# A change to a kernel

A Trainium2 kernel in raw Bass. Each change is traced through the code before it is run; then its result is given, and at the end why.

## The inputs

The reference program's inputs, by name, type and shape:

~~~text
dense_ctx: float32 [2048, 16]
ids: int32 [2048, 27]
tbl_0: float32 [12500, 128]
tbl_1: float32 [1250, 128]
tbl_2: float32 [1250, 128]
tbl_3: float32 [12500, 128]
tbl_4: float32 [12500, 128]
tbl_5: float32 [1250, 128]
tbl_6: float32 [1250, 128]
tbl_7: float32 [1000, 128]
tbl_8: float32 [1000, 128]
tbl_9: float32 [12500, 128]
tbl_10: float32 [125000, 128]
tbl_11: float32 [1250, 128]
tbl_12: float32 [12500, 128]
tbl_13: float32 [12500, 128]
tbl_14: float32 [12500, 128]
tbl_15: float32 [12500, 128]
tbl_16: float32 [1000, 128]
tbl_17: float32 [1000, 128]
tbl_18: float32 [1000, 128]
tbl_19: float32 [1000, 128]
tbl_20: float32 [1250, 128]
tbl_21: float32 [1000, 128]
tbl_22: float32 [1000, 128]
tbl_23: float32 [1250, 128]
tbl_24: float32 [1000, 128]
tbl_25: float32 [1250, 128]
tbl_26: float32 [1000, 128]
W_top1: float32 [367, 512]
b_top1: float32 [512]
W_top2: float32 [512, 256]
b_top2: float32 [256]
W_top3: float32 [256, 1]
~~~

## The kernel

This version passes the check below. Lines that stand in the diff are not repeated here, as marked.

~~~python
import concourse.bass as bass
from concourse import mybir
from contextlib import ExitStack
VOCAB = [12500, 1250, 1250, 12500, 12500, 1250, 1250, 1000, 1000, 12500, 125000, 1250, 12500, 12500,
         12500, 12500, 1000, 1000, 1000, 1000, 1250, 1000, 1000, 1250, 1000, 1250, 1000]
F = len(VOCAB)
D = 128
SAMPLES = 2048
DENSE = 16
H1, H2 = 512, 256
P = 128
BLOCK = 256
# ... lines 13 to 28 stand in the diff
FILL = 16
GBANKS = BLOCK // (QUADS * FILL)
RING = (F - 1) // 2
WRAPPED = F + RING
ZCHUNKS = 3
AROWS = F // ZCHUNKS
ZROWS = AROWS * RING
DROWS = [0, 5, 11]
DFROM = [0, 0, 5]
# ... lines 38 to 51 stand in the diff
    with ctx:
        def sb(name, shape, dt):
            return ctx.enter_context(nc.sbuf_tensor(name, shape, dt))
        def pb(name):
            return ctx.enter_context(nc.psum_tensor(name, [P, 512], f32))
        def sem(name):
# ... lines 58 to 104 stand in the diff
        picked_copied = sem("picked_copied")
        turned = sem("turned")
        turned_copied = sem("turned_copied")
# ... lines 108 to 181 stand in the diff
            sp.wait_ge(y_stored, 16)
        @block.gpsimd
        def _(pool):
            pool.iota(row_int[:], pattern=[[1, CHUNKS]], base=0, channel_multiplier=CHUNKS)\
                .then_inc(rows_counted, 1)
            pool.memset(ident[:], 0.0).then_inc(ident_zeroed, 1)
            pool.wait_ge(ident_zeroed, 1)
            pool.affine_select(out=ident[:], in_=ident[:], compare_op=ALU.not_equal, fill=1.0, base=0,
                               pattern=[[-1, P]], channel_multiplier=1).then_inc(ident_made, 1)
            def step(b, p, u):
                pool.wait_ge(idx_in[p], (u + 1) * 16)
                pool.sem_inc(gathers_begun, 1)
                for h in range(HALVES):
                    for g in range(NG):
                        pool.indirect_dma_start(
                            emb[:, p, h, g], None, tables[GATHERED[g]],
                            bass.IndirectOffsetOnAxis(idx[:, p, h, g:g + 1], 0),
                        ).then_inc(gathered[p][h][g // GROUP], 16)
# ... lines 200 to 409 stand in the diff
    import concourse.bacc as _bacc
    from concourse import mybir as _mybir
    from concourse.bass_utils import run_bass_kernel_spmd as _run
    nc = _bacc.Bacc("TRN2", target_bir_lowering=False, num_devices=1)
    given = {n: _np.asarray(a) for n, a in inputs.items()}
# ... lines 415 to 421 stand in the diff
        "w1_dense": given["W_top1"][F * (F - 1) // 2:],
        "b1": given["b_top1"], "w2": given["W_top2"], "b2": given["b_top2"], "w3": given["W_top3"],
    }
    laid |= {f"tbl_{f}": given[f"tbl_{f}"] for f in range(F)}
    arrays, ap = {}, {}
    for name, a in laid.items():
        a = _np.ascontiguousarray(a)
        arrays[f"in_{name}"] = a
        ap[name] = nc.dram_tensor(f"in_{name}", a.shape, _mybir.dt.from_np(a.dtype), kind="ExternalInput").ap()
    out = nc.dram_tensor("out_y", (P, BLOCKS * HALVES), _mybir.dt.float32, kind="ExternalOutput").ap()
    dlrm_tower(nc, ap["ids_g"], ap["ids_p"], [ap[f"tbl_{f}"] for f in range(F)], ap["dense_t"],
               ap["w1_pairs"], ap["w1_dense"], ap["b1"], ap["w2"], ap["b2"], ap["w3"], out)
    y = _run(nc, [arrays], core_ids=[0]).results[0]["out_y"]
    y = y.reshape(QUADS // HALVES, HALVES, HSPAN, BLOCKS, HALVES).transpose(3, 1, 4, 0, 2)
    return _np.ascontiguousarray(y.reshape(SAMPLES, 1))
~~~

## The check

Each version is built for the chip and then run in the instruction-level simulator with its race detector on. The run must end, and the outputs must be finite and agree with the reference within bounds. A version can fail by a data race, a semaphore race, a deadlock, NaN or inf, wrong values, a read of memory that it has not written, or a refusal by the build. The simulator fills memory that was never written with NaN and refuses most reads of bytes that still belong to an earlier tile.

## Change 1, to the kernel above

~~~diff
--- before.py
+++ after.py
@@ -13,16 +13,17 @@
 BLOCKS = SAMPLES // BLOCK
 HALVES = BLOCK // P
 CHUNKS = 8
-PICKED = [f for f in range(F) if VOCAB[f] == 1000][:7]
+PICKED = [f for f in range(F) if VOCAB[f] == 1000][:9]
 GATHERED = [f for f in range(F) if f not in PICKED]
 ROWS = 1000 // CHUNKS
 PLACES = GATHERED + PICKED
 NG, NP = len(GATHERED), len(PICKED)
-PARTS = 3
-GROUP = 4
+ROWS_T = F + NP
+GROUP = 3
 GROUPS = NG // GROUP
 TBANKS = HALVES * GROUPS
 PBANKS = (NP + 1) // 2
+ONEHOTS = 4
 QUADS = 4
 SPAN = BLOCK // QUADS
 HSPAN = P // QUADS
@@ -38,14 +39,18 @@
 N1, N2 = H1 // P, H2 // P
 def pair_rows():
     rows = []
-    for a in range(F):
+    for c in range(ZCHUNKS):
         for k in range(1, RING + 1):
-            i, j = PLACES[a], PLACES[(a + k) % F]
-            i, j = max(i, j), min(i, j)
-            rows.append(i * (i - 1) // 2 + j)
+            for a in range(c * AROWS, (c + 1) * AROWS):
+                i, j = PLACES[a], PLACES[(a + k) % F]
+                i, j = max(i, j), min(i, j)
+                rows.append(i * (i - 1) // 2 + j)
     return rows
+def row_of(place, p):
+    return NP + place if p else F - 1 - place
 def dlrm_tower(nc, ids_g, ids_p, tables, dense_t, w1_pairs, w1_dense, b1, w2, b2, w3, out):
-    f32, bf16, i32, f16 = mybir.dt.float32, mybir.dt.bfloat16, mybir.dt.int32, mybir.dt.float16
+    f32, f32r = mybir.dt.float32, mybir.dt.float32r
+    i32, f16 = mybir.dt.int32, mybir.dt.float16
     ALU = mybir.AluOpType
     ACT = mybir.ActivationFunctionType
     ctx = ExitStack()
@@ -58,47 +63,51 @@
             return ctx.enter_context(nc.semaphore(name))
         idx = sb("idx", [P, 2, HALVES, NG], i32)
         emb = sb("emb", [P, 2, HALVES, NG, D], f32)
-        emb_t = sb("emb_t", [P, 2, F, BLOCK], f32)
-        parts = sb("parts", [ROWS, NP, PARTS, CHUNKS, D], bf16)
-        stage = sb("stage", [ROWS, 2, CHUNKS * D], f32)
-        rest = sb("rest", [ROWS, CHUNKS * D], f32)
-        ids_wide = sb("ids_wide", [ROWS, NP, BLOCK], i32)
-        ids_half = sb("ids_half", [ROWS, NP, BLOCK], f16)
+        emb_t = sb("emb_t", [P, ROWS_T, BLOCK], f32)
+        parts = sb("parts", [ROWS, NP, 2, CHUNKS, D], f32r)
+        ids_wide = sb("ids_wide", [ROWS, 2, 2 * BLOCK], i32)
+        ids_half = sb("ids_half", [ROWS, 2, 2 * BLOCK], f16)
         row_int = sb("row_int", [P, CHUNKS], i32)
         row_no = sb("row_no", [P, CHUNKS], f32)
-        onehot = sb("onehot", [ROWS, 4, 2, 2 * BLOCK], bf16)
+        onehot = sb("onehot", [ROWS, ONEHOTS, 2 * BLOCK], f32r)
         ident = sb("ident", [P, P], f32)
         gram = sb("gram", [P, F, SPAN], f32)
-        z = sb("z", [P, 2, ZCHUNKS, BLOCK], f32)
-        w1_sb = sb("w1_sb", [P, ZCHUNKS, H1], f32)
-        w2_sb = sb("w2_sb", [P, N1, H2], f32)
+        z = sb("z", [P, ZCHUNKS, BLOCK], f32)
+        z_parts = sb("z_parts", [P, 2, ZCHUNKS, BLOCK], f32r)
+        w1_parts = sb("w1_parts", [P, 2, ZCHUNKS, H1], f32r)
+        w2_parts = sb("w2_parts", [P, 2, N1, H2], f32r)
         w3_sb = sb("w3_sb", [P, N2], f32)
         b1_sb = sb("b1_sb", [P, N1], f32)
         b2_sb = sb("b2_sb", [P, N2], f32)
-        hid1 = sb("hid1", [P, N1, BLOCK], f32)
-        hid2 = sb("hid2", [P, N2, BLOCK], f32)
+        hid = sb("hid", [P, 2, BLOCK], f32)
+        hid1_parts = sb("hid1_parts", [P, 2, N1, BLOCK], f32r)
         y_sb = sb("y_sb", [P, BLOCKS, HALVES], f32)
+        stage = emb_t[0:ROWS, NP:F].rearrange("p f s -> p (f s)")
+        STAGES = (F - NP) * BLOCK // (CHUNKS * D)
+        w1_stage = emb_t[:, F:ROWS_T].rearrange("p f s -> p (f s)")
+        w2_stage = gram[:].rearrange("p f s -> p (f s)")
         gram_dram = nc.dram_tensor("gram_dram", (2, QUADS, 32, WRAPPED, SPAN), f32, kind="Internal").ap()
         p_turn = [pb(f"p_turn{i}") for i in range(2)]
         p_pick = [pb(f"p_pick{i}") for i in range(2)]
         p_gram = [pb(f"p_gram{i}") for i in range(2)]
         p_mlp = [pb(f"p_mlp{i}") for i in range(2)]
-        table_in = [sem(f"table_in{i}") for i in range(2)]
+        table_in = [sem(f"table_in{i}") for i in range(STAGES)]
         weights_in = sem("weights_in")
         idx_in = [sem(f"idx_in{i}") for i in range(2)]
-        wide_in = sem("wide_in")
+        wide_in = [sem(f"wide_in{i}") for i in range(2)]
         gathers_begun = sem("gathers_begun")
         gathered = [[[sem(f"gathered{p}{h}{g}") for g in range(GROUPS)] for h in range(HALVES)]
                     for p in range(2)]
+        z_in = sem("z_in")
         ident_zeroed = sem("ident_zeroed")
         ident_made = sem("ident_made")
         rows_counted = sem("rows_counted")
         rows_known = sem("rows_known")
         gram_zeroed = sem("gram_zeroed")
-        part_high = sem("part_high")
-        part_rest = sem("part_rest")
-        part_mid = sem("part_mid")
+        table_high = sem("table_high")
         table_split = sem("table_split")
+        weight_high = sem("weight_high")
+        weight_split = sem("weight_split")
         ids_halved = sem("ids_halved")
         onehot_made = sem("onehot_made")
         onehot_used = sem("onehot_used")
@@ -108,74 +117,109 @@
         gram_done = sem("gram_done")
         gram_copied = sem("gram_copied")
         gram_stored = sem("gram_stored")
-        z_in = [sem(f"z_in{i}") for i in range(2)]
+        z_high = sem("z_high")
+        z_split = sem("z_split")
         sum1_done = sem("sum1_done")
-        hid1_ready = sem("hid1_ready")
+        hid1_out = sem("hid1_out")
+        hid1_high = sem("hid1_high")
+        hid1_split = sem("hid1_split")
         sum2_done = sem("sum2_done")
-        hid2_ready = sem("hid2_ready")
+        hid2_out = sem("hid2_out")
         y_done = sem("y_done")
         y_copied = sem("y_copied")
         y_stored = sem("y_stored")
         WEIGHT_LOADS = ZCHUNKS + 2 + 4
+        WEIGHT_PIECES = ZCHUNKS + 1
         Z_LOADS = ZCHUNKS * QUADS + 2
+        ZK = [ZROWS + d for d in DROWS]
+        def before(b, p, u):
+            return b - 1, 1 - p, (u + p - 1)
+        def after(b, p, u):
+            return b + 1, 1 - p, (u + p)
+        def embeddings(p, place, n, sample, samples):
+            step = row_of(1, p) - row_of(0, p)
+            return bass.AP(emb_t, row_of(place, p) * BLOCK + sample,
+                           [[ROWS_T * BLOCK, P], [step * BLOCK, n]] + ([[1, samples]] if samples > 1 else []))
+        def is_(b, n):
+            return isinstance(b, int) and b == n
         def blocks(eng, step):
             step(0, 0, 0)
             with eng.Fori(0, BLOCKS // 2 - 1) as i:
                 step(i * 2 + 1, 1, i)
                 step(i * 2 + 2, 0, i + 1)
             step(BLOCKS - 1, 1, BLOCKS // 2 - 1)
+        def tables_of(w):
+            return range(2 * w, min(2 * w + 2, NP))
         block = ctx.enter_context(nc.Block())
         @block.sync
         def _(sp):
             def load_idx(b, p):
                 sp.dma_start(idx[:, p], ids_g[bass.ds(b, 1)].rearrange("o p h g -> (o p) h g"))\
                     .then_inc(idx_in[p], 16)
-            def load_wide(b):
-                sp.dma_start(ids_wide[:], ids_p[bass.ds(b, 1)].rearrange("o n s -> o (n s)")
-                             .broadcast_to([ROWS, NP * BLOCK]))\
-                    .then_inc(wide_in, 16)
+            def load_wide(b, p, w):
+                n = len(tables_of(w))
+                sp.dma_start(ids_wide[:, (p + w) % 2, 0:n * BLOCK],
+                             ids_p[bass.ds(b, 1), 2 * w:2 * w + n].rearrange("o n s -> o (n s)")
+                             .broadcast_to([ROWS, n * BLOCK])).then_inc(wide_in[(p + w) % 2], 16)
+            def load_table(n):
+                if n >= STAGES:
+                    sp.wait_ge(table_split, n - STAGES + 1)
+                sp.dma_start(stage[:, n % STAGES * CHUNKS * D:(n % STAGES + 1) * CHUNKS * D],
+                             tables[PICKED[n]].rearrange("(p c) d -> p (c d)", c=CHUNKS))\
+                    .then_inc(table_in[n % STAGES], 16)
             load_idx(0, 0)
-            load_wide(0)
-            for n in range(NP):
-                if n >= 2:
-                    sp.wait_ge(part_high, n - 1)
-                    sp.wait_ge(part_rest, n - 1)
-                sp.dma_start(stage[:, n % 2], tables[PICKED[n]].rearrange("(p c) d -> p (c d)", c=CHUNKS))\
-                    .then_inc(table_in[n % 2], 16)
+            for w in range(PBANKS):
+                if w >= 2:
+                    sp.wait_ge(ids_halved, w - 1)
+                load_wide(0, 0, w)
+                for n in tables_of(w):
+                    load_table(n)
             for c in range(ZCHUNKS):
-                sp.dma_start(w1_sb[0:ZROWS, c], w1_pairs[c * ZROWS:(c + 1) * ZROWS, :]).then_inc(weights_in, 16)
+                sp.dma_start(w1_stage[0:ZROWS, c * H1:(c + 1) * H1], w1_pairs[c * ZROWS:(c + 1) * ZROWS, :])\
+                    .then_inc(weights_in, 16)
                 if DROWS[c]:
-                    sp.dma_start(w1_sb[ZROWS:ZROWS + DROWS[c], c], w1_dense[DFROM[c]:DFROM[c] + DROWS[c], :])\
-                        .then_inc(weights_in, 16)
-            sp.dma_start(w2_sb[:], w2.rearrange("(k p) n -> p k n", p=P)).then_inc(weights_in, 16)
+                    sp.dma_start(w1_stage[ZROWS:ZK[c], c * H1:(c + 1) * H1],
+                                 w1_dense[DFROM[c]:DFROM[c] + DROWS[c], :]).then_inc(weights_in, 16)
+            sp.dma_start(w2_stage[:, 0:N1 * H2].rearrange("p (k n) -> p k n", k=N1),
+                         w2.rearrange("(k p) n -> p k n", p=P)).then_inc(weights_in, 16)
             with nc.allow_non_contiguous_dma(reason="small vectors, one value per partition"):
                 sp.dma_start(w3_sb[:], w3.rearrange("(k p) o -> p (k o)", p=P)).then_inc(weights_in, 16)
                 sp.dma_start(b1_sb[:], b1.rearrange("(k p) -> p k", p=P)).then_inc(weights_in, 16)
                 sp.dma_start(b2_sb[:], b2.rearrange("(k p) -> p k", p=P)).then_inc(weights_in, 16)
+            for w in range(2):
+                sp.wait_ge(ids_halved, PBANKS + w - 1)
+                load_wide(1, 1, w)
             def step(b, p, u):
-                last = isinstance(b, int) and b == BLOCKS - 1
-                if not last:
-                    if not isinstance(b, int):
+                if not is_(b, BLOCKS - 1):
+                    if not is_(b, 0):
                         sp.wait_ge(turned, b * TBANKS)
                     load_idx(b + 1, 1 - p)
-                    sp.wait_ge(ids_halved, b + 1)
-                    load_wide(b + 1)
+                    for w in range(2, PBANKS + 2):
+                        sp.wait_ge(ids_halved, (b + 1) * PBANKS + (w - 1))
+                        if w < PBANKS:
+                            load_wide(b + 1, 1 - p, w)
+                        else:
+                            load_wide(b + 2, p, w - PBANKS)
                 sp.wait_ge(gram_copied, (b + 1) * GBANKS)
                 rows = gram_dram[p].rearrange("q a b s -> (q a) b s")
                 sp.dma_start(rows[:, 0:F], gram[:]).then_inc(gram_stored, 16)
                 sp.dma_start(rows[:, F:WRAPPED], gram[:, 0:RING]).then_inc(gram_stored, 16)
                 sp.wait_ge(gram_stored, (b + 1) * 32)
+                if not is_(b, 0):
+                    sp.wait_ge(z_split, b * ZCHUNKS)
                 for c in range(ZCHUNKS):
                     for q in range(QUADS):
+                        a = c * AROWS
+                        at = a if p else F - 1 - a
+                        step = WRAPPED if p else -WRAPPED
                         pairs = bass.AP(gram_dram.tensor,
-                                        ((p * QUADS + q) * 32 + c * AROWS) * WRAPPED * SPAN
-                                        + (c * AROWS + 1) * SPAN,
-                                        [[(WRAPPED + 1) * SPAN, AROWS], [SPAN, RING], [1, SPAN]])
-                        sp.dma_start(z[0:ZROWS, p, c, q * SPAN:(q + 1) * SPAN], pairs).then_inc(z_in[p], 16)
+                                        (((p * QUADS + q) * 32 + at) * WRAPPED + a + 1) * SPAN,
+                                        [[SPAN, RING], [(step + 1) * SPAN, AROWS], [1, SPAN]])
+                        sp.dma_start(z[0:ZROWS, c, q * SPAN:(q + 1) * SPAN], pairs).then_inc(z_in, 16)
                     if DROWS[c]:
-                        sp.dma_start(z[ZROWS:ZROWS + DROWS[c], p, c],
+                        sp.dma_start(z[ZROWS:ZK[c], c],
                                      dense_t[DFROM[c]:DFROM[c] + DROWS[c], bass.ds(b, 1), :]
-                                     .rearrange("d o s -> d (o s)")).then_inc(z_in[p], 16)
+                                     .rearrange("d o s -> d (o s)")).then_inc(z_in, 16)
             blocks(sp, step)
             sp.wait_ge(y_copied, BLOCKS + 1)
             sp.dma_start(out, y_sb[:].rearrange("p b h -> p (b h)")).then_inc(y_stored, 16)
@@ -200,210 +244,280 @@
             blocks(pool, step)
         @block.tensor
         def _(pe):
-            def turn(b, p, u):
-                for h in range(HALVES):
-                    for g in range(GROUPS):
-                        r = h * GROUPS + g
-                        pe.wait_ge(gathered[p][h][g], (u + 1) * (16 * GROUP))
-                        if not (isinstance(b, int) and b == 0 and r < 2):
-                            pe.wait_ge(turned_copied, b * TBANKS + (r - 1))
-                        for k in range(GROUP):
-                            last = pe.transpose(p_turn[r % 2][:, k * P:(k + 1) * P],
-                                                emb[:, p, h, g * GROUP + k], ident[:])
-                        last.then_inc(turned, 1)
-            def grams(b, p):
-                pe.wait_ge(turned_copied, (b + 1) * TBANKS)
-                pe.wait_ge(picked_copied, (b + 1) * PBANKS)
-                for v in range(GBANKS):
-                    h, from_ = v // (HSPAN // FILL), v % (HSPAN // FILL) * FILL
-                    if not (isinstance(b, int) and b == 0 and v < 2):
+            def turn(b, p, u, h):
+                for g in range(GROUPS):
+                    r = h * GROUPS + g
+                    pe.wait_ge(gathered[p][h][g], (u + 1) * (16 * GROUP))
+                    if not (is_(b, 0) and r < 2):
+                        pe.wait_ge(turned_copied, b * TBANKS + (r - 1))
+                    for k in range(GROUP):
+                        last = pe.transpose(p_turn[r % 2][:, k * P:(k + 1) * P],
+                                            emb[:, p, h, g * GROUP + k], ident[:])
+                    last.then_inc(turned, 1)
+            def grams(b, p, h):
+                pe.wait_ge(turned_copied, b * TBANKS + (h + 1) * GROUPS)
+                if h == 0:
+                    pe.wait_ge(picked_copied, (b + 1) * PBANKS)
+                for part in range(HSPAN // FILL):
+                    v = h * (HSPAN // FILL) + part
+                    if not (is_(b, 0) and v < 2):
                         pe.wait_ge(gram_copied, b * GBANKS + (v - 1))
                     for k in range(FILL):
                         for q in range(QUADS):
-                            s = h * P + q * HSPAN + from_ + k
-                            e = emb_t[:, p, :, s]
+                            s = h * P + q * HSPAN + part * FILL + k
+                            e = emb_t[:, 0 if p == 0 else NP:F if p == 0 else ROWS_T, s]
                             last = pe.matmul(p_gram[v % 2][32 * q:32 * q + F, k * F:(k + 1) * F],
                                              e, e, start=True, stop=True)
                     last.then_inc(gram_done, 1)
-            def pick(b, w, ints):
-                pair = range(2 * w, min(2 * w + 2, NP))
-                if ints:
-                    pe.wait_ge(table_split, pair[-1] + 1)
-                if not (ints and w < 2):
+            def pick(b, p, u, w):
+                if is_(b, 0):
+                    pe.wait_ge(table_split, tables_of(w)[-1] + 1)
+                if not (is_(b, 0) and w < 2):
                     pe.wait_ge(picked_copied, b * PBANKS + (w - 1))
-                for k in range(4):
-                    pe.wait_ge(onehot_made, b * (4 * PBANKS) + (4 * w + k + 1))
-                    for c in range(2):
-                        for n in pair:
-                            cols = slice((n % 2) * BLOCK, (n % 2 + 1) * BLOCK)
-                            for part in range(PARTS):
-                                first = k == 0 and c == 0 and part == 0
-                                last = pe.matmul(p_pick[w % 2][:, cols], parts[:, n, part, 2 * k + c],
-                                                 onehot[:, k, c, cols], start=first and n == pair[0],
-                                                 stop=k == 3 and c == 1 and part == PARTS - 1,
-                                                 skip_group_check=True)
-                    if k < 3:
-                        last.then_inc(onehot_used, 1)
-                last.then_inc(onehot_used, 1)
+                for c in range(CHUNKS):
+                    pe.wait_ge(onehot_made, b * (CHUNKS * PBANKS) + (CHUNKS * w + c + 1))
+                    for n in tables_of(w):
+                        cols = slice(n % 2 * BLOCK, (n % 2 + 1) * BLOCK)
+                        for part in range(2):
+                            last = pe.matmul(p_pick[(p + w) % 2][:, cols], parts[:, n, part, c],
+                                             onehot[:, c % ONEHOTS, cols],
+                                             start=c == 0 and part == 0 and n % 2 == 0,
+                                             stop=c == CHUNKS - 1 and part == 1, skip_group_check=True)
+                    last.then_inc(onehot_used, 1)
             def layer1(b, p, u):
-                pe.wait_ge(z_in[p], (u + 1) * (16 * Z_LOADS))
+                pe.wait_ge(z_split, (b + 1) * ZCHUNKS)
                 for n in range(N1):
-                    if n < 2:
+                    if n == 0:
                         pe.wait_ge(y_copied, b + 1)
-                    else:
-                        pe.wait_ge(hid1_ready, b * N1 + (n - 1))
+                    elif n >= 2:
+                        pe.wait_ge(hid1_out, b * N1 + (n - 1))
                     for c in range(ZCHUNKS):
-                        k = ZROWS + DROWS[c]
-                        last = pe.matmul(p_mlp[n % 2][:, 0:BLOCK], w1_sb[0:k, c, n * P:(n + 1) * P],
-                                         z[0:k, p, c], start=c == 0, stop=c == ZCHUNKS - 1)
+                        for wp, zp in ((0, 0), (0, 1), (1, 0)):
+                            last = pe.matmul(p_mlp[n % 2][:, 0:BLOCK],
+                                             w1_parts[0:ZK[c], wp, c, n * P:(n + 1) * P],
+                                             z_parts[0:ZK[c], zp, c], start=c == 0 and wp == zp == 0,
+                                             stop=c == ZCHUNKS - 1 and wp == 1)
                     last.then_inc(sum1_done, 1)
             def layer2(b):
-                pe.wait_ge(hid1_ready, (b + 1) * N1)
+                pe.wait_ge(hid1_split, (b + 1) * N1)
                 for m in range(N2):
                     for n in range(N1):
-                        last = pe.matmul(p_mlp[m][:, 0:BLOCK], w2_sb[:, n, m * P:(m + 1) * P],
-                                         hid1[:, n], start=n == 0, stop=n == N1 - 1)
+                        for wp, hp in ((0, 0), (0, 1), (1, 0)):
+                            last = pe.matmul(p_mlp[m][:, 0:BLOCK], w2_parts[:, wp, n, m * P:(m + 1) * P],
+                                             hid1_parts[:, hp, n], start=n == 0 and wp == hp == 0,
+                                             stop=n == N1 - 1 and wp == 1)
                     last.then_inc(sum2_done, 1)
             def layer3(b):
-                pe.wait_ge(hid2_ready, (b + 1) * N2)
+                pe.wait_ge(hid2_out, (b + 1) * N2)
                 for s in range(HALVES):
                     for m in range(N2):
-                        last = pe.matmul(p_mlp[0][:, s:s + 1], hid2[:, m, s * P:(s + 1) * P],
+                        last = pe.matmul(p_mlp[0][:, s:s + 1], hid[:, m, s * P:(s + 1) * P],
                                          w3_sb[:, m:m + 1], start=m == 0, stop=m == N2 - 1)
                 last.then_inc(y_done, 1)
             def step(b, p, u):
-                whole = isinstance(b, int)
-                turn(b, p, u)
-                grams(b, p)
-                later = not (whole and b == 0)
-                more = not (whole and b == BLOCKS - 1)
-                before = u - 1 + p if not whole else (b - 1) // 2
-                if later:
-                    layer1(b - 1, 1 - p, before)
-                if more:
-                    pick(b + 1, 0, False)
-                    pick(b + 1, 1, False)
-                if later:
-                    layer2(b - 1)
-                if more:
-                    pick(b + 1, 2, False)
-                    pick(b + 1, 3, False)
-                if later:
-                    layer3(b - 1)
+                nxt, old = after(b, p, u), before(b, p, u)
+                more, has_old = not is_(b, BLOCKS - 1), not is_(b, 0)
+                turn(b, p, u, 0)
+                grams(b, p, 0)
+                if more:
+                    pick(*nxt, 0)
+                if has_old:
+                    layer1(*old)
+                if more:
+                    pick(*nxt, 1)
+                if has_old:
+                    layer2(old[0])
+                if more:
+                    pick(*nxt, 2)
+                if has_old:
+                    layer3(old[0])
+                if more:
+                    pick(*nxt, 3)
+                turn(b, p, u, 1)
+                if more:
+                    pick(*nxt, 4)
+                grams(b, p, 1)
             pe.wait_ge(ident_made, 1)
             pe.wait_ge(gram_zeroed, 1)
             for w in range(PBANKS):
-                pick(0, w, True)
-            pe.wait_ge(weights_in, 16 * WEIGHT_LOADS)
+                pick(0, 0, 0, w)
+            pe.wait_ge(weight_split, WEIGHT_PIECES)
             blocks(pe, step)
-            layer1(BLOCKS - 1, 1, BLOCKS // 2 - 1)
+            layer1(BLOCKS - 1, 1, 0)
             layer2(BLOCKS - 1)
             layer3(BLOCKS - 1)
         @block.scalar
         def _(act):
-            def high(n):
-                act.wait_ge(table_in[n % 2], 16 * (n // 2 + 1))
-                act.activation(parts[:, n, 0].rearrange("p c d -> p (c d)"), stage[:, n % 2], ACT.Copy)\
-                    .then_inc(part_high, 1)
-            def mid(n):
-                act.wait_ge(part_rest, n + 1)
-                act.activation(parts[:, n, 1].rearrange("p c d -> p (c d)"), rest[:], ACT.Copy)\
-                    .then_inc(part_mid, 1)
-            for n in range(NP):
-                high(n)
-                mid(n)
+            def halve_ids(b, p, u, w):
+                cols = slice(0, len(tables_of(w)) * BLOCK)
+                s = (p + w) % 2
+                act.wait_ge(wide_in[s], u * (16 * PBANKS) + 16 * ((PBANKS * p + w) // 2 + 1))
+                act.activation(ids_half[:, s, cols], ids_wide[:, s, cols], ACT.Copy).then_inc(ids_halved, 1)
+            def copy_picked(b, p, w):
+                n = tables_of(w)
+                act.wait_ge(onehot_used, b * (CHUNKS * PBANKS) + CHUNKS * (w + 1))
+                act.activation(embeddings(p, NG + n[0], len(n), 0, BLOCK),
+                               p_pick[(p + w) % 2][:, 0:len(n) * BLOCK].rearrange("p (n s) -> p n s", s=BLOCK),
+                               ACT.Copy).then_inc(picked_copied, 1)
+            def copy_turned(b, p, h):
+                for g in range(GROUPS):
+                    r = h * GROUPS + g
+                    act.wait_ge(turned, b * TBANKS + (r + 1))
+                    act.activation(embeddings(p, g * GROUP, GROUP, h * P, P),
+                                   p_turn[r % 2][:, 0:GROUP * P].rearrange("p (k s) -> p k s", k=GROUP),
+                                   ACT.Copy).then_inc(turned_copied, 1)
+            def copy_gram(b, p, h):
+                for part in range(HSPAN // FILL):
+                    v = h * (HSPAN // FILL) + part
+                    act.wait_ge(gram_done, b * GBANKS + (v + 1))
+                    if v == 0 and not is_(b, 0):
+                        act.wait_ge(gram_stored, b * 32)
+                    columns = bass.AP(gram, (0 if p else F - 1) * SPAN + v * FILL,
+                                      [[F * SPAN, P], [SPAN if p else -SPAN, F], [1, FILL]])
+                    act.activation(columns, p_gram[v % 2][:, 0:FILL * F].rearrange("p (k f) -> p f k", f=F),
+                                   ACT.Copy)\
+                        .then_inc(gram_copied, 1)
+            def high_of_z(b):
+                act.wait_ge(z_in, (b + 1) * (16 * Z_LOADS))
+                for c in range(ZCHUNKS):
+                    act.activation(z_parts[0:ZK[c], 0, c], z[0:ZK[c], c], ACT.Copy).then_inc(z_high, 1)
             def layer1_out(b):
                 for n in range(N1):
                     act.wait_ge(sum1_done, b * N1 + (n + 1))
-                    act.activation(hid1[:, n], p_mlp[n % 2][:, 0:BLOCK], ACT.Relu, bias=b1_sb[:, n:n + 1])\
-                        .then_inc(hid1_ready, 1)
+                    if n >= 2:
+                        act.wait_ge(hid1_split, b * N1 + (n - 1))
+                    act.activation(hid[:, n % 2], p_mlp[n % 2][:, 0:BLOCK], ACT.Relu, bias=b1_sb[:, n:n + 1])\
+                        .then_inc(hid1_out, 1)
+                    act.wait_ge(hid1_out, b * N1 + (n + 1))
+                    act.activation(hid1_parts[:, 0, n], hid[:, n % 2], ACT.Copy).then_inc(hid1_high, 1)
             def layer2_out(b):
                 for m in range(N2):
                     act.wait_ge(sum2_done, b * N2 + (m + 1))
-                    act.activation(hid2[:, m], p_mlp[m][:, 0:BLOCK], ACT.Relu, bias=b2_sb[:, m:m + 1])\
-                        .then_inc(hid2_ready, 1)
+                    act.activation(hid[:, m], p_mlp[m][:, 0:BLOCK], ACT.Relu, bias=b2_sb[:, m:m + 1])\
+                        .then_inc(hid2_out, 1)
+            for w in range(PBANKS):
+                for n in tables_of(w):
+                    act.wait_ge(table_in[n % STAGES], 16 * (n // STAGES + 1))
+                    act.activation(parts[:, n, 0].rearrange("p c d -> p (c d)"),
+                                   stage[:, n % STAGES * CHUNKS * D:(n % STAGES + 1) * CHUNKS * D], ACT.Copy)\
+                        .then_inc(table_high, 1)
+                    if n == 2 * w:
+                        if w >= 2:
+                            copy_picked(0, 0, w - 2)
+                        halve_ids(0, 0, 0, w)
+            act.wait_ge(weights_in, 16 * WEIGHT_LOADS)
+            for c in range(ZCHUNKS):
+                act.activation(w1_parts[0:ZK[c], 0, c], w1_stage[0:ZK[c], c * H1:(c + 1) * H1], ACT.Copy)\
+                    .then_inc(weight_high, 1)
+            act.activation(w2_parts[:, 0].rearrange("p k n -> p (k n)"), w2_stage[:, 0:N1 * H2], ACT.Copy)\
+                .then_inc(weight_high, 1)
+            for w in range(PBANKS - 2, PBANKS):
+                copy_picked(0, 0, w)
+            act.wait_ge(table_split, NP)
+            act.wait_ge(weight_split, WEIGHT_PIECES)
             def step(b, p, u):
-                whole = isinstance(b, int)
-                for h in range(HALVES):
-                    for g in range(GROUPS):
-                        r = h * GROUPS + g
-                        act.wait_ge(turned, b * TBANKS + (r + 1))
-                        act.activation(emb_t[:, p, g * GROUP:(g + 1) * GROUP, h * P:(h + 1) * P],
-                                       p_turn[r % 2][:].rearrange("p (k s) -> p k s", k=GROUP), ACT.Copy)\
-                            .then_inc(turned_copied, 1)
-                for v in range(GBANKS):
-                    h, from_ = v // (HSPAN // FILL), v % (HSPAN // FILL) * FILL
-                    act.wait_ge(gram_done, b * GBANKS + (v + 1))
-                    if v == 0 and not (whole and b == 0):
-                        act.wait_ge(gram_stored, b * 32)
-                    at = h * HSPAN + from_
-                    act.activation(gram[:, :, at:at + FILL],
-                                   p_gram[v % 2][:, 0:FILL * F].rearrange("p (k f) -> p f k", f=F), ACT.Copy)\
-                        .then_inc(gram_copied, 1)
-                if not (whole and b == 0):
-                    layer1_out(b - 1)
-                    layer2_out(b - 1)
-            act.wait_ge(weights_in, 16 * WEIGHT_LOADS)
+                nxt, old = after(b, p, u), before(b, p, u)
+                more, has_old = not is_(b, BLOCKS - 1), not is_(b, 0)
+                if more:
+                    halve_ids(*nxt, 0)
+                    halve_ids(*nxt, 1)
+                copy_turned(b, p, 0)
+                copy_gram(b, p, 0)
+                if has_old:
+                    high_of_z(old[0])
+                if more:
+                    copy_picked(nxt[0], nxt[1], 0)
+                    halve_ids(*nxt, 2)
+                if has_old:
+                    layer1_out(old[0])
+                if more:
+                    copy_picked(nxt[0], nxt[1], 1)
+                    halve_ids(*nxt, 3)
+                if has_old:
+                    layer2_out(old[0])
+                if more:
+                    copy_picked(nxt[0], nxt[1], 2)
+                    halve_ids(*nxt, 4)
+                    copy_picked(nxt[0], nxt[1], 3)
+                copy_turned(b, p, 1)
+                if more:
+                    copy_picked(nxt[0], nxt[1], 4)
+                copy_gram(b, p, 1)
             blocks(act, step)
+            high_of_z(BLOCKS - 1)
             layer1_out(BLOCKS - 1)
             layer2_out(BLOCKS - 1)
         @block.vector
         def _(dve):
+            def make(b, p, w, chunks):
+                cols = slice(0, len(tables_of(w)) * BLOCK)
+                if chunks[0] == 0:
+                    dve.wait_ge(ids_halved, b * PBANKS + (w + 1))
+                for c in chunks:
+                    if not (is_(b, 0) and w == 0 and c < ONEHOTS):
+                        dve.wait_ge(onehot_used, b * (CHUNKS * PBANKS) + (CHUNKS * w + c - ONEHOTS + 1))
+                    dve.tensor_scalar(onehot[:, c % ONEHOTS, cols], ids_half[:, (p + w) % 2, cols],
+                                      row_no[0:ROWS, c:c + 1], None, ALU.is_equal).then_inc(onehot_made, 1)
+            early, late = range(0, ONEHOTS), range(ONEHOTS, CHUNKS)
+            def low_of_z(b):
+                dve.wait_ge(z_high, (b + 1) * ZCHUNKS)
+                for c in range(ZCHUNKS):
+                    dve.tensor_tensor(z_parts[0:ZK[c], 1, c], z[0:ZK[c], c],
+                                      z_parts[0:ZK[c], 0, c].bitcast(f32), ALU.subtract).then_inc(z_split, 1)
+            def low_of_hid1(b):
+                for n in range(N1):
+                    dve.wait_ge(hid1_high, b * N1 + (n + 1))
+                    dve.tensor_tensor(hid1_parts[:, 1, n], hid[:, n % 2], hid1_parts[:, 0, n].bitcast(f32),
+                                      ALU.subtract).then_inc(hid1_split, 1)
+            def copy_y(b):
+                dve.wait_ge(y_done, b + 1)
+                dve.tensor_copy(y_sb[:, bass.ds(b, 1)].rearrange("p o h -> p (o h)"),
+                                p_mlp[0][:, 0:HALVES]).then_inc(y_copied, 1)
             dve.memset(y_sb[:], 0.0).then_inc(y_copied, 1)
             dve.memset(p_gram[0][:], 0.0)
             dve.memset(p_gram[1][:], 0.0).then_inc(gram_zeroed, 1)
             dve.wait_ge(rows_counted, 1)
             dve.tensor_copy(row_no[:], row_int[:]).then_inc(rows_known, 1)
             dve.wait_ge(rows_known, 1)
-            for n in range(NP):
-                dve.wait_ge(part_high, n + 1)
-                if n >= 1:
-                    dve.wait_ge(table_split, n)
-                dve.tensor_tensor(rest[:], stage[:, n % 2], parts[:, n, 0].rearrange("p c d -> p (c d)"),
-                                  ALU.subtract).then_inc(part_rest, 1)
-                dve.wait_ge(part_mid, n + 1)
-                dve.tensor_tensor(parts[:, n, 2].rearrange("p c d -> p (c d)"), rest[:],
-                                  parts[:, n, 1].rearrange("p c d -> p (c d)"),
-                                  ALU.subtract).then_inc(table_split, 1)
-            def narrow(b):
-                dve.wait_ge(wide_in, (b + 1) * 16)
-                dve.tensor_copy(ids_half[:], ids_wide[:]).then_inc(ids_halved, 1)
-                dve.wait_ge(ids_halved, b + 1)
-            def make(b, w):
-                have = min(2, NP - 2 * w)
-                for k in range(4):
-                    if not (isinstance(b, int) and b == 0 and w == 0):
-                        dve.wait_ge(onehot_used, b * (4 * PBANKS) + (4 * w + k - 3))
-                    for c in range(2):
-                        last = dve.tensor_scalar(
-                            onehot[:, k, c, 0:have * BLOCK],
-                            ids_half[:, 2 * w:2 * w + have].rearrange("p n s -> p (n s)"),
-                            row_no[0:ROWS, 2 * k + c:2 * k + c + 1], None, ALU.is_equal)
-                    last.then_inc(onehot_made, 1)
-            def copy_picked(b, p, w):
-                have = min(2, NP - 2 * w)
-                dve.wait_ge(onehot_used, b * (4 * PBANKS) + 4 * (w + 1))
-                dve.tensor_copy(emb_t[:, p, NG + 2 * w:NG + 2 * w + have].rearrange("p n s -> p (n s)"),
-                                p_pick[w % 2][:, 0:have * BLOCK]).then_inc(picked_copied, 1)
-            def look_up(b, p):
-                narrow(b)
-                for w in range(PBANKS):
-                    make(b, w)
-                    if w >= 1:
-                        copy_picked(b, p, w - 1)
-                copy_picked(b, p, PBANKS - 1)
-            def copy_y(b):
-                dve.wait_ge(y_done, b + 1)
-                dve.tensor_copy(y_sb[:, bass.ds(b, 1)].rearrange("p o h -> p (o h)"),
-                                p_mlp[0][:, 0:HALVES]).then_inc(y_copied, 1)
+            for w in range(PBANKS):
+                for n in tables_of(w):
+                    dve.wait_ge(table_high, n + 1)
+                    dve.tensor_tensor(parts[:, n, 1].rearrange("p c d -> p (c d)"),
+                                      stage[:, n % STAGES * CHUNKS * D:(n % STAGES + 1) * CHUNKS * D],
+                                      parts[:, n, 0].rearrange("p c d -> p (c d)").bitcast(f32),
+                                      ALU.subtract).then_inc(table_split, 1)
+                make(0, 0, w, range(CHUNKS))
+            dve.wait_ge(weight_high, WEIGHT_PIECES)
+            for c in range(ZCHUNKS):
+                dve.tensor_tensor(w1_parts[0:ZK[c], 1, c], w1_stage[0:ZK[c], c * H1:(c + 1) * H1],
+                                  w1_parts[0:ZK[c], 0, c].bitcast(f32), ALU.subtract).then_inc(weight_split, 1)
+            dve.tensor_tensor(w2_parts[:, 1].rearrange("p k n -> p (k n)"), w2_stage[:, 0:N1 * H2],
+                              w2_parts[:, 0].rearrange("p k n -> p (k n)").bitcast(f32),
+                              ALU.subtract).then_inc(weight_split, 1)
             def step(b, p, u):
-                whole = isinstance(b, int)
-                if not (whole and b == BLOCKS - 1):
-                    look_up(b + 1, 1 - p)
-                if not (whole and b == 0):
-                    copy_y(b - 1)
-            look_up(0, 0)
+                (n, np_, _), old = after(b, p, u), before(b, p, u)
+                more, has_old = not is_(b, BLOCKS - 1), not is_(b, 0)
+                if more:
+                    make(n, np_, 0, early)
+                if has_old:
+                    low_of_z(old[0])
+                if more:
+                    make(n, np_, 0, late)
+                    make(n, np_, 1, early)
+                if has_old:
+                    low_of_hid1(old[0])
+                if more:
+                    make(n, np_, 1, late)
+                    make(n, np_, 2, range(CHUNKS))
+                    make(n, np_, 3, early)
+                if has_old:
+                    copy_y(old[0])
+                if more:
+                    make(n, np_, 3, late)
+                    make(n, np_, 4, range(CHUNKS))
             blocks(dve, step)
+            low_of_z(BLOCKS - 1)
+            low_of_hid1(BLOCKS - 1)
             copy_y(BLOCKS - 1)
 def kernel(**inputs):
     import numpy as _np
@@ -415,7 +529,8 @@
     ids = given["ids"]
     laid = {
         "ids_g": ids[:, GATHERED].reshape(BLOCKS, HALVES, P, NG).transpose(0, 2, 1, 3),
-        "ids_p": ids[:, PICKED].reshape(BLOCKS, BLOCK, NP).transpose(0, 2, 1),
+        "ids_p": _np.concatenate([ids[:, PICKED], _np.zeros((BLOCK, NP), ids.dtype)])
+        .reshape(BLOCKS + 1, BLOCK, NP).transpose(0, 2, 1),
         "dense_t": given["dense_ctx"].reshape(BLOCKS, HALVES, QUADS, HSPAN, DENSE)
         .transpose(4, 0, 2, 1, 3).reshape(DENSE, BLOCKS, BLOCK),
         "w1_pairs": given["W_top1"][pair_rows()],
~~~

### Trace

1. Hunks in order.
- Constants: `PICKED` takes 9 tables. The 1000s sit at 7, 8, 16-19, 21, 22, 24, 26, which is ten. So NP=9, NG=18, GROUP=3, GROUPS=6, TBANKS=12, PBANKS=5, ROWS_T=36, ONEHOTS=4, GBANKS=4.
- `pair_rows` becomes chunk, k, a; `row_of` is new.
- Buffers: `emb_t` becomes one overlapped 36-row buffer; `stage`, `w1_stage`, `w2_stage` alias `emb_t` and `gram`; hi/lo f32r pairs appear; `z` is single; `hid` is shared.
- Semaphores: `table_in` ×4, `wide_in` ×2, `z_in` ×1, plus the high/split ones.
- sync: ids loaded per pair of tables, and new z addresses.
- tensor: halves of turn/grams are interleaved with picks and layers.
- scalar: takes the id halving and all large PSUM copies.
- vector: one-hots, low parts, `copy_y`.
- host: `ids_p` gains a zero block.

2. Space per partition, in bytes: idx 288, emb 36864, emb_t 36864, parts 73728, ids_wide 4096, ids_half 2048, rows 64, onehot 8192, ident 512, gram 6912, z 3072, z_parts 6144, w1_parts 12288, w2_parts 8192, small vectors 32, hid 2048, hid1_parts 8192, y 64. The total is 209600. The Trainium skill's SBUF page gives 224−16 KiB, about 208 KiB, usable. It fits by about 3,200 bytes. PSUM still uses eight banks.

3. Do the aliases collide? `stage` is rows 9..26, 4608 floats, so STAGES=4. `w1_stage` is rows 27..35, 2304 floats for 1536; `w2_stage` uses 1024 of 1728. In the prelude `copy_picked(0,0,w)` writes places 18..26 at rows 8..0, clear of all stages. `copy_turned` of block 0 writes rows 26..9, and block 1's picks write rows 27..35. Both follow `act.wait_ge(table_split, NP)` and `act.wait_ge(weight_split, WEIGHT_PIECES)`, as does the first write of `gram`. Closed.

4. Do the two parities of `emb_t` collide? Block 1's places 0..17 are rows 9..26, the rows of block 0 reversed. `copy_turned(1,1,0)` writes columns 0..127 of them after ACT's `copy_gram(0,0,1)`, which waited for every `gram_done` of block 0. `copy_turned(b,p,1)` writes columns 128..255 while `grams(b,p,0)` reads 0..127. Next-block picks go to rows 27..35 while block 0 reads 0..26, and to rows 0..8 while odd blocks read 9..35. All separated.

5. Table loading. Load n≥4 waits `table_split` ≥ n−3, so table n−4 is split, and the split itself waited on `table_high`. `table_in` slot 0 gets 16, 32, 48 for n=0, 4, 8, matching `16 * (n // STAGES + 1)`. Weight loads: 3+2+1+3 = 9 = WEIGHT_LOADS.

6. The ids ring. Load number i=10u+5p+w uses slot (p+w)%2, and is number 5u+(5p+w)//2+1 in its slot, exactly the halving wait. Prelude w=2 waits `ids_halved` 1; block 1's first two wait 4 and 5. In step b, w=2..6 wait 5(b+1)+1..5: each is the halving of the slot's previous occupant. Only one DMA is in flight per semaphore. At b=6, `load_wide(8, ...)` reads the ninth block, which the host concatenates. `ids_half` is rewritten by `halve_ids(*nxt, 2)` after `copy_picked(..., 0)`, whose `onehot_used` implies those one-hots were made; the first two halvings of a step follow last step's `copy_picked` 3 and 4. Closed.

7. One-hots and picks. Making global chunk g=8i+c waits `onehot_used` ≥ g−3, so chunk g−4 in that slot is used. Bank (p+w)%2 for pick i waits `picked_copied` ≥ i−1, so pick i−2 is copied out. For the odd table of a pair, `start` is false; the even table's start cleared the bits of the whole bank, so the odd table's first write overwrites its own columns, as the PSUM page states. Pick 4 holds one table, and `len(n) * BLOCK` narrows the source of its copy to 256 columns.

8. Prelude liveness. ACT's order is high 0, halve 0, high 1, high 2, halve 1, high 3, high 4, copy 0, halve 2. High 4 needs SP past `ids_halved` 1 and `table_split` 1. Copy 0 needs pick 0, which needs tables 0, 1 and DVE's `make` 0. Halve 2 feeds `make` 2 after tables 4 and 5. Pick 4 needs `picked_copied` 3, and ACT performs copy 2 before halve 4. No cycle.

9. Can a middle step, b=3, stall? PE runs turn0, grams0, pick0, layer1, pick1, layer2, pick2, layer3, pick3, turn1, pick4, grams1.
- Pick 0's late chunks wait for DVE `low_of_z(2)`, which waits for ACT `high_of_z` after `copy_gram` 0; its z was issued by SP's step 2.
- Layer1 then feeds `layer1_out`, with `hid1_split` coming from `low_of_hid1`. DVE reaches that after `make` 1 early, which needs pick 0 only.
- `copy_y` waits layer3, which follows pick 2 and `layer2_out`; `make` 2 and `make` 3 early precede it, and halve 3 precedes `layer2_out` on ACT.
- Halve 4 precedes copy 3, so `make` 4 and pick 4 proceed; turn1's copies follow copy 3.
SP blocks on `ids_halved` 5(b+1)+5, which ACT grants without needing this step's z. The step completes.

10. z and gram. SP waits `z_split` ≥ 3b before refilling `z`, so its ACT and DVE readers are done. `z_parts` is rewritten after ACT's `sum1_done` waits for the previous block. `gram_dram[p]` is restored two steps later; the intervening step waited for that z to be split. Z_LOADS = 12+2, matching the DMAs issued.

11. Are the reversed indices right? For p=0, matmul row and column f stand for place 26−f. The copy reverses columns (`(F - 1) * SPAN`, step −SPAN), while partitions stay reversed. The z read starts at row 26−9c and column 9c+1, and each next a moves −WRAPPED+1. So partition k·9+a holds (place a, place a+k+1), the new order of `pair_rows`. At c=2 the rows run 8..0, inside the tensor; the last column is 18+1+12+8 = 39 of 40. For p=1 the step is +WRAPPED. Consistent.

12. `hid` sharing. ACT waits `hid1_out` before rereading, and `hid1_split` n−1 before overwriting slot n%2. `layer2_out` follows `sum2_done`, whose matmuls waited for all four splits. The next block's `hid` write follows layer1, gated by `y_copied`, hence after layer3's reads. `p_mlp[0]` and `p_mlp[1]` are gated by the same `y_copied` and by `hid2_out`.

13. Legality and values. f32r operands are written as f32r by ACT or DVE and read back as f32 for the subtraction. DVE's two SBUF inputs all start at partition 0. Ids under 1000 are exact in f16. Dropping only the low×low product leaves a small error. The Trainium skill does not say how f32r rounds, nor whether the builder takes a negative access-pattern step; these remain the uncertain points.

14. Weighing: no fault was found on any traced schedule. The riskiest access is `copy_turned` of the next block into the rows the current grams read. It is closed by `act.wait_ge(gram_done, b * GBANKS + (v + 1))` earlier on ACT. A pass is forecast, with residual risk in a builder refusal or an unseen ordering.

Verdict before the run: it passes the check (chance of passing: 82 in 100).

### Result

The version failed with a semaphore race.

~~~text
SemaphoreRace: The program ends on core 0 but no engine of the core is ordered after these semaphore increments. Wait for each on core 0 before the program ends (a plain Pool drain also waits for Pool's own DMAs):
  semaphore $107 wide_in0: SP (I-258) (incremented it to 336)
  semaphore $108 wide_in1: SP (I-266) (incremented it to 336)
~~~

## Trying a fix

The message says that SP's last increments of `wide_in0` and `wide_in1`, each to 336, have no engine ordered after them. The change prefetches two id pairs through `load_wide(b + 2, p, w - PBANKS)`. At b=6 that loads pairs 0 and 1 of the added ninth block, which nobody halves. Each slot receives (8·5 + 2)/2 = 21 loads, or 21·16 = 336, while the last halving wait on each slot is for 20·16 = 320. Step 6 follows the read of the ninth block but not its completion. A repair can wait for 336 on both semaphores before the end. Skipping the loads would need b=6 peeled out of the `Fori` loop, so SP waits after `blocks(sp, step)`. The idx, gather, weight, z and gram loads all have final waits.

~~~diff
--- before.py
+++ after.py
@@ -222,4 +222,6 @@
                                      .rearrange("d o s -> d (o s)")).then_inc(z_in, 16)
             blocks(sp, step)
+            for s in range(2):
+                sp.wait_ge(wide_in[s], 16 * (BLOCKS * PBANKS // 2 + 1))
             sp.wait_ge(y_copied, BLOCKS + 1)
             sp.dma_start(out, y_sb[:].rearrange("p b h -> p (b h)")).then_inc(y_stored, 16)
~~~

Each new wait asks for 16·(8·5//2 + 1) = 336, exactly the total in the message, so SP is ordered after both last prefetches. Both were issued in step 6 after their slots were halved, so the waits cannot deadlock, and no buffer grows. The remaining risk is a second fault that the end-of-program report hid, most likely values out of bounds from the f32r split. That risk looks small. Chance of passing: 86 in 100.

The patched version passed the check.

The pass confirms that waiting for 336 on both slots supplies the missing order; the patched version was not run on a chip. It cures the fault and keeps the prefetch, but the two unused loads of block 8 and the zero block that feeds them remain. ACT, which already waits on `wide_in`, could hold the same waits after its last block. "Skipping the loads would need b=6 peeled" is too strong: bounding the prefetch inside the loop would also skip them.

## Why change 1 failed

The rule comes from the message: every semaphore increment by a DMA has to be ordered before the program's end, even that of a DMA whose data nobody reads.

Before the change the counts matched. `load_wide(b + 1)` ran only when `last` was false, so there were eight loads, and `narrow(b)` waited for each one, the last at 8×16 = 128. The closing waits on `y_copied` and `y_stored` do not depend on the two extra DMAs.

The stray data is never read, so the outputs would be unharmed. Whether an increment could outlive the program on a chip was not tested.

The trace in hindsight. Step 6 is where it went wrong. It noticed that "At b=6, `load_wide(8, ...)` reads the ninth block, which the host concatenates", and closed on the source being in bounds. It checked that each halving waits for its load, but never that each load has a halving.

The guard `more` stops `halve_ids` at block 7, while SP's guard `if not is_(b, BLOCKS - 1)` still lets the loads through at b=6. Comparing 21 loads with 20 halvings per slot would have shown it. Step 14 therefore ranked the wrong access as riskiest.

Step 13's doubt about a builder refusal is not borne out: the message comes from a program that was built, and the patched version passed with the same access patterns and f32r operands.

To carry over. When a change makes a DMA prefetch run further ahead, count each semaphore's total increments against its largest wait, and ask who waits for the loads issued past the last block. A source that is in bounds does not answer that.
